# A change to a kernel

A Trainium2 kernel in raw Bass for eight cores. Each change is traced through the code before it is run; then its result is given, and at the end why.

## The inputs

From the reference program:

~~~python
kernel_name = 'mk_decoder_preln_d1_seqx_r4_e43b97'
~~~

The reference program's inputs, by name, type and shape, before any split over the cores:

~~~text
x: float32 [16, 112, 512]
ctx_2048: float32 [16, 375, 512]
mask_BxS2_ik0: int32 [16, 375]
L0_attn_Wq: float32 [512, 512]
L0_attn_Wk: float32 [512, 512]
L0_attn_Wv: float32 [512, 512]
L0_attn_Wo: float32 [512, 512]
L0_attn_Wdown: float32 [32, 32]
L0_attn_Wup: float32 [32, 32]
L0_xattn_Wq: float32 [512, 512]
L0_xattn_bq: float32 [512]
L0_xattn_Wk: float32 [512, 512]
L0_xattn_bk: float32 [512]
L0_xattn_Wv: float32 [512, 512]
L0_xattn_bv: float32 [512]
L0_xattn_Wo: float32 [512, 512]
L0_xattn_bo: float32 [512]
L0_xattn_ln_gamma: float32 [512]
L0_xattn_ln_beta: float32 [512]
L0_xattn_residual_scale: float32 []
L0_ffn_W1: float32 [2048, 512]
L0_ffn_W2: float32 [512, 2048]
L0_ffn_W3: float32 [2048, 512]
~~~

## The kernel

This version passes the check below. Parts that the changes do not touch are left out, as marked.

~~~python
import math
from contextlib import ExitStack
import concourse.bass as bass
from concourse import mybir
F32 = mybir.dt.float32
F32R = mybir.dt.float32r
I32 = mybir.dt.int32
ALU = mybir.AluOpType
ACT = mybir.ActivationFunctionType
AX_X = mybir.AxisListType.X
CORES = 8
B, T, D = 16, 112, 512
NB = B // CORES
S = 375
H, DH = 16, 32
F = 2048
P = 128
KC = D // P
HQ = P // DH
PT = NB * T
QT = HQ * T
KT = 3
KP = S // KT
SE = S + 1
EPS = 1e-5
SCALE = float(DH) ** -0.5
CLIP = 50.0
TOP, BOTTOM = math.exp(CLIP), math.exp(-CLIP)
HC = 256
CHUNKS = F // HC
FT = F // P
HSCALE = float(F) ** -0.5
W2T = 4
# ... lines 34 to 62 stand in the diff
    pe.matmul(out, w[0], m[0], start=start, stop=False)
    pe.matmul(out, w[0], m[1], start=False, stop=False)
# ... lines 65 to 80 stand in the diff
        home = {}
        cursor = [nc.sbuf_base]
        def sb(name, shape, dt=F32):
            home[name] = -(-cursor[0] // 32) * 32
            cursor[0] = home[name] + 4 * math.prod(shape[1:])
            return nc.alloc_sbuf_tensor_at(name, shape, dt, offset=home[name])
        def over(name, first, shape, dt=F32):
            return nc.alloc_sbuf_tensor_at(name, shape, dt, offset=home[first])
        def sem(name):
            return scope.enter_context(nc.semaphore(name))
        s = {n: sem(n) for n in SEMS}
        x_in = [sem(f"x_in_{j}") for j in range(NB)]
        arrived = {(n, h): sem(f"in_{n}_{h}") for n in SPLITS for h in range(2)}
        slots = [[sb(f"slot{n}_{part}", [P, KC * D], F32R) for part in ("hi", "lo")] for n in range(6)]
        raw = [sb(f"raw{n}", [P, KC * D]) for n in range(2)]
        x = sb("x", [T, NB, D])
        xn_rows = sb("xn", [P, NB * D])
# ... lines 98 to 115 stand in the diff
        bq, bk = sb("bq", [P, KC]), sb("bk", [P, KC])
        mask, maskf, bound = sb("mask", [KP, NB * KT], I32), sb("maskf", [KP, NB * KT]), sb("bound", [KP, NB * KT])
        rs, rs2 = sb("rs", [P, 1]), sb("rs2", [P, 1])
        st, mv = sb("st", [T, NB, 6]), sb("mv", [T, NB, 2])
        veps, rstd = sb("veps", [T, NB]), sb("rstd", [T, NB])
        yst, ymv, ysc = sb("yst", [T, NB, 6]), sb("ymv", [T, NB, 2]), sb("ysc", [T, NB, 4])
        mx, bias = sb("mx", [T, KC, HQ]), sb("bias", [T, KC, HQ])
# ... lines 123 to 129 stand in the diff
        e = work[0:T, 1024:1024 + 2 * QT].rearrange("t (b h q) -> t b h q", b=2, h=HQ)
        pt = work[0:T, 1920:1920 + 2 * QT].rearrange("t (b n) -> t b n", b=2)
        oraw = work[:, 2816:2816 + NB * QT].rearrange("p (j n) -> p j n", j=NB)
        e2 = work[0:KP, 0:2 * HQ * QT].rearrange("p (b h n) -> p b h n", b=2, h=HQ)
        rz = cross[:, KC * PT:KC * PT + NB * QT].rearrange("p (b h t) -> p b h t", b=2 * NB, h=2)
        on = cross[:, KC * PT + NB * QT:KC * PT + 2 * NB * QT].rearrange("p (b h t) -> p b h t", b=2 * NB, h=2)
        bo_row, ones_row = work[0:1, 4032:4032 + D], ones[0:1, :]
# ... lines 137 to 145 stand in the diff
        def context(n):
            return [part[:, 0:KC * SE].rearrange("p (c s) -> p c s", c=KC) for part in slots[SLOT[f"ctx{n}"]]]
# ... lines 148 to 154 stand in the diff
        def source(name):
            return {"wv": wv_raw, "ctx0": ctx0_raw}.get(name) if name in ("wv", "ctx0") else raw[STAGED.index(name) % 2][:]
        def halves(name, half):
            if name[:3] == "ctx":
                r = slice(2 * half, 2 * half + 2)
# ... lines 160 to 189 stand in the diff
                    elif name == "xo":
                        src = dram[name].rearrange("(h r) (m n) -> r h m n", h=HQ, m=KC)
                        dst = source(name).rearrange("p (h n) -> p h n", h=HQ)
                        hs_ = slice(2 * half, 2 * half + 2)
                        for mt in range(KC):
                            sp.dma_start(dst[DH * mt:DH * (mt + 1), hs_], src[:, hs_, mt]).then_inc(arrived[name, half], 16)
                        continue
                    else:
                        n = KC * D // 2
                        dst = source(name)[:, half * n:(half + 1) * n]
# ... lines 200 to 206 left out
            for g in range(HQ):
                r = slice(DH * g, DH * g + DH)
                sp.dma_start(down_bd[r, r], dram["wdown_t"]).then_inc(s["diag_in"], 16)
                sp.dma_start(up_bd[r, r], dram["wup"]).then_inc(s["diag_in"], 16)
            load("wv")
            load("ctx0")
            for dst, name in ((bq[:], "bq"), (bk[:], "bk"), (mask[:], "mask")):
# ... lines 214 to 220 stand in the diff
            for name in STAGED[3:]:
                load(name)
                if name == "xo":
                    sp.wait_ge(s["split_lo"], lo_count("ctx0", 1))
                    sp.dma_start(bo_row, dram["bo"]).then_inc(s["bo_in"], 16)
            for j in range(NB):
                sp.wait_ge(s["out_ready"], j + 1)
# ... lines 228 to 230 left out
        def _(pool):
# ... lines 232 to 239 left out
            def normalise(u):
                pool.wait_ge(s["rtotal_done"], u + 1)
                pool.tensor_tensor(e[:, u % 2], e[:, u % 2], rtotal[:, u % 2].unsqueeze(2).to_broadcast([T, HQ, T]),
                                   ALU.mult).then_inc(s["norm_done"], 1)
            def delta_scale(j):
                pool.wait_ge(s["yaggr_done"], j + 1)
                for step, (a, b, op) in enumerate(((ymv[:, j, 1:2], rs2[0:T], ALU.mult), (ysc[:, j, 0:1], eps[0:T, 0:1], ALU.add),
                                                   (ysc[:, j, 1:2], minus_half[0:T, 0:1], ALU.pow), (ysc[:, j, 2:3], rs[0:T], ALU.mult))):
                    if step:
                        pool.wait_ge(s["ysc_step"], 4 * j + step)
# ... lines 250 to 275 stand in the diff
            pool.memset(minus_half[:], -0.5).then_inc(s["consts_done"], 1)
            pool.memset(ones[:], 1.0).then_inc(s["consts_done"], 1)
            pool.wait_ge(s["consts_done"], 3)
            for j in range(NB):
                inverse_deviation(0, (j,))
            for part in bd:
                pool.memset(f32(part[:]), 0.0).then_inc(s["kbd_zeroed"], 1)
            for u in range(UNITS):
                normalise(u)
            inverse_deviation(1, range(NB))
            pool.wait_ge(s["wide_in"], 48)
# ... lines 287 to 318 stand in the diff
                    last = pe.transpose(out[:, c * T:(c + 1) * T], xn[:, j, c * P:(c + 1) * P], ident[0:T, 0:T])
                last.then_inc(s["xt_ready"], 1)
            def project(name, mts, out, ready, staged=False):
                w = weight(name)
                for o, mt in enumerate(mts):
                    for c in range(KC):
                        if staged and o == 0 and c % 2 == 0:
                            split_ready(name, c // 2)
                        last = three_pass(pe, out[:, o * PT:(o + 1) * PT], both(w, slice(None), c, slice(mt * P, (mt + 1) * P)),
                                          both(xt, slice(None), c), c == 0, c == KC - 1)
                last.then_inc(s[ready], 1)
            def rows(name, j, tokens, out, first=True):
                w = weight(name)
                for c in range(KC):
                    last = three_pass(pe, out, both(tokens, slice(None), c, slice(j * T, (j + 1) * T)), both(w, slice(None), c),
                                      first and c == 0, c == KC - 1)
                return last
            def context_keys(n, mt):
                w, ctx, out = weight("xk"), context(n), bank[4 + mt % 2]
                for c in range(KC):
                    last = three_pass(pe, out[:, 0:SE], both(w, slice(None), c, slice(mt * P, (mt + 1) * P)),
# ... lines 340 to 384 left out
            def cross_attend(s_):
                j, kt = s_ // KT, s_ % KT
                for h in range(HQ):
                    out = out_bank(j, h // 2)
                    pe.wait_ge(s["clip_done"], HQ * s_ + h + 1)
                    for sums in range(2):
                        at = (2 * sums + h % 2) * T
                        for mt in range(KC):
                            head = mt * HQ + h
                            w = ones[:, 0:DH] if sums else v2[:, j, kt, head * DH:(head + 1) * DH]
                            last = pe.matmul(out[DH * mt:DH * (mt + 1), at:at + T], w, e2[:, s_ % 2, h, mt * T:(mt + 1) * T],
                                             start=kt == 0 and at == 0, stop=kt == KT - 1, skip_group_check=True)
                last.then_inc(s["cav_ready"], 1)
            def cross_output(j, parts=range(KC)):
# ... lines 399 to 402 left out
                for c in parts:
                    pe.wait_ge(s["cot_lo"], 2 * j + c // 2 + 1)
                    last = three_pass(pe, out, both(xt, slice(None), c, slice(j * T, (j + 1) * T)), both(w, slice(None), c),
# ... lines 406 to 464 stand in the diff
            pe.wait_ge(s["xt_lo_done"], 2)
            project("wk", (0, 1), bank[0], "k_ready", staged=True)
            project("wk", (2, 3), bank[1], "k_ready")
            pe.wait_ge(s["diag_in"], 16 * 2 * HQ)
            pe.matmul(bank[5][:, 0:P], down_bd, down_bd, start=True, stop=True)
            pe.matmul(bank[5][:, P:2 * P], down_bd, up_bd, start=True, stop=True).then_inc(s["folds_ready"], 1)
# ... lines 471 to 539 left out
            for s_ in range(NB * KT):
# ... lines 541 to 543 left out
                if s_ == KT + 1:
                    split_ready("xo")
                    pe.wait_ge(s["bo_in"], 16)
                    cross_output(0)
            cross_attend(NB * KT - 1)
            transpose_x(2, 0, out_bank(0, 1))
# ... lines 550 to 572 stand in the diff
                for half in which:
# ... lines 574 to 583 stand in the diff
                act.activation(xt[0][:, :, j * T:(j + 1) * T], src[:, 0:QT].rearrange("p (c t) -> p c t", c=KC),
                               ACT.Copy).then_inc(s["xt_hi_done"], 1)
            def diagonal_hi(mts, src, done):
                for o, mt in enumerate(mts):
                    for g in range(HQ):
                        r = slice(DH * g, DH * (g + 1))
                        dst, part = bd[0][r, mt, :, g], src[r, o * PT:(o + 1) * PT].rearrange("p (j t) -> p j t", j=NB)
                        last = act.activation(dst, part, ACT.Copy)
# ... lines 592 to 599 left out
            def exp(u):
# ... lines 601 to 605 left out
                for h in range(HQ):
                    last = act.activation(e[:, u % 2, h], bank[u % 4][0:T, h * T:(h + 1) * T], ACT.Exp, bias=bias[:, mt, h:h + 1],
                                          scale=SCALE, accum_out=total[:, u % 2, h:h + 1])
# ... lines 609 to 621 left out
            def cross_exp(s_):
                if s_ >= 2:
                    act.wait_ge(s["cav_ready"], s_ - 1)
                for h in range(HQ):
                    act.wait_ge(s["cs_ready"], HQ * s_ + h + 1)
                    act.activation(e2[:, s_ % 2, h], bank[h][0:KP, 0:QT], ACT.Exp, scale=SCALE).then_inc(s["cexp_done"], 1)
            def cross_out_hi(j):
# ... lines 629 to 656 stand in the diff
            split_hi("wk", (1,))
            split_hi("wq")
            split_hi("wv")
            act.wait_ge(s["kbd_zeroed"], 2)
# ... lines 661 to 663 left out
            for half in range(2):
                act.wait_ge(s["q_ready"], half + 1)
                act.activation(qraw[:, 2 * half:2 * half + 2].rearrange("p c n -> p (c n)"), bank[2 + half][:, 0:2 * PT],
                               ACT.Copy).then_inc(s["qraw_done"], 1)
# ... lines 668 to 674 stand in the diff
            for half in range(2):
                act.wait_ge(s["qf_ready"], half + 1)
                act.activation(xt[0][:, 2 * half:2 * half + 2].rearrange("p c n -> p (c n)"), bank[6 + half][:, 0:2 * PT],
                               ACT.Copy).then_inc(s["q_hi_done"], 1)
            act.wait_ge(s["small_in"], 64)
# ... lines 680 to 707 left out
            for s_ in range(NB * KT):
                cross_exp(s_)
                if s_ == KT:
                    cross_out_hi(0)
                if s_ in CROSS_SPLITS:
# ... lines 713 to 750 stand in the diff
                    dve.bn_stats(st[:, j], x[:, j]).then_inc(s["stats_done"], 1)
                dve.wait_ge(s["stats_done"], n + 1)
                dve.memset(fence[:], 0.0)
                for j in rows_:
                    dve.bn_aggr(mv[:, j], st[:, j]).then_inc(s["aggr_done"], 1)
            def apply(r, rows_, ready):
                dve.wait_ge(s["rstd_done"], ready)
                for j in rows_:
                    dve.tensor_scalar(xn[:, j], x[:, j], mv[:, j, 0:1], rstd[:, j:j + 1], ALU.subtract, ALU.mult).then_inc(s["xn_done"], 1)
            def x_lo(r, j, src):
                dve.wait_ge(s["xt_hi_done"], NB * r + j + 1)
                dve.tensor_tensor(xt[1][:, :, j * T:(j + 1) * T], src[:, 0:QT].rearrange("p (c t) -> p c t", c=KC),
                                  f32(xt[0][:, :, j * T:(j + 1) * T]), ALU.subtract).then_inc(s["xt_lo_done"], 1)
            def diagonal_lo(mts, src, hi_done, done):
                dve.wait_ge(s[hi_done], mts[-1] + 1)
                for o, mt in enumerate(mts):
                    for g in range(HQ):
                        r = slice(DH * g, DH * (g + 1))
                        hi, lo = bd[0][r, mt, :, g], bd[1][r, mt, :, g]
                        part = src[r, o * PT:(o + 1) * PT].rearrange("p (j t) -> p j t", j=NB)
# ... lines 771 to 794 left out
                dve.tensor_tensor(x[:, j], src[0:T, :], x[:, j], ALU.add).then_inc(s["x1_done"], 1)
# ... lines 796 to 807 left out
            def cross_out_lo(j):
                for p in range(2):
                    dve.wait_ge(s["cot_hi"], 2 * j + p + 1)
                    part = slice(2 * p, 2 * p + 2), slice(j * T, (j + 1) * T)
# ... lines 812 to 819 left out
            def delta_gamma(j):
# ... lines 821 to 823 left out
                dve.scalar_tensor_tensor(out=xn[:, j], in0=out_bank(j, 0)[0:T, :], scalar=ymv[:, j, 0:1], in1=gamma,
                                         op0=ALU.subtract, op1=ALU.mult).then_inc(s["yg_done"], 1)
            def add_delta(j):
                dve.wait_ge(s["ysc_step"], 4 * j + 4)
                dve.wait_ge(s["yg_done"], j + 1)
                dve.wait_ge(s["xb_done"], j + 1)
                dve.memset(fence[:], 0.0)
# ... lines 831 to 865 stand in the diff
            for j in range(NB):
                dve.wait_ge(x_in[j], 16)
# ... lines 868 to 876 left out
            dve.wait_ge(s["folds_ready"], 1)
            dve.tensor_copy(fold_q[:], bank[5][:, 0:P]).then_inc(s["folds_done"], 1)
            dve.tensor_copy(fold_v[:], bank[5][:, P:2 * P]).then_inc(s["folds_done"], 1)
            for half in range(2):
# ... lines 881 to 888 stand in the diff
                                  f32(xt[0][:, 2 * half:2 * half + 2].rearrange("p c n -> p (c n)")), ALU.subtract).then_inc(s["q_lo_done"], 1)
            dve.wait_ge(s["small_in"], 64)
# ... lines 891 to 914 left out
            dve.tensor_copy(maskf[:], mask[:]).then_inc(s["mask_step"], 1)
            dve.wait_ge(s["mask_step"], 1)
            dve.tensor_scalar(bound[:], maskf[:], 0.5, TOP, ALU.is_gt, ALU.mult).then_inc(s["mask_step"], 1)
            dve.wait_ge(s["mask_step"], 2)
            dve.tensor_scalar(bound[:], bound[:], BOTTOM, None, ALU.add).then_inc(s["mask_step"], 1)
            dve.tensor_scalar(rs[:], rs[:], 0.0, 0.3, ALU.max, ALU.min).then_inc(s["rs_step"], 1)
            dve.wait_ge(s["rs_step"], 1)
            dve.tensor_tensor(rs2[:], rs[:], rs[:], ALU.mult).then_inc(s["rs_step"], 1)
# ... lines 923 to 935 left out
            dve.wait_ge(s["mask_step"], 3)
            for s_ in range(KT + 1):
                clip(s_)
                if s_ in CROSS_SPLITS:
                    split_lo(*CROSS_SPLITS[s_])
            cross_out(0)
            cross_out_lo(0)
# ... lines 943 to 948 stand in the diff
            cross_out(1)
# ... lines 950 to 989 stand in the diff
def layouts(i):
    import numpy as np
# ... lines 992 to 995 left out
    def hidden(w):
        return w.T.reshape(KC, P, CHUNKS, HC).transpose(2, 1, 0, 3).reshape(CHUNKS, P, KC * HC)
# ... lines 998 to 1029 left out
    dram = {n[3:]: nc.dram_tensor(n, a.shape, mybir.dt.from_np(a.dtype), kind="ExternalInput").ap() for n, a in cores[0].items()}
# ... lines 1031 to 1034 left out
~~~

## The check

Each version is built for the chip and then run in the instruction-level simulator with its race detector on. The run must end, and the outputs must be finite and agree with the reference within bounds. A version can fail by a data race, a semaphore race, a deadlock, NaN or inf, wrong values, a read of memory that it has not written, or a refusal by the build. The simulator fills memory that was never written with NaN and refuses most reads of bytes that still belong to an earlier tile.

## Change 1, to the kernel above

~~~diff
--- before.py
+++ after.py
@@ -34,29 +34,21 @@
 PIECES = FT // W2T
 UNITS = NB * KC
 TS = 4
-HSLOTS = 6
-GROUP = FT // 2
-FFN_STEPS = [("rows", 0), ("rows", 1), ("turn", 0), ("rows", 2), ("turn", 1), ("had", 0), ("had", 1), ("rows", 3), ("turn", 2),
-             ("had", 2), ("had", 3), ("up", 8), ("turn", 3), ("had", 4), ("had", 5), ("up", 9), ("had", 6), ("had", 7), ("up", 10),
-             ("had", 8), ("up", 11), ("had", 9), ("up", 12), ("had", 10), ("up", 13), ("had", 11), ("up", 14), ("had", 12),
-             ("up", 15), ("had", 13), ("down", 0), ("had", 14), ("down", 1), ("had", 15)] + [("down", n) for n in range(2, FT)]
-HIDDEN_ORDER = [f for step, n in FFN_STEPS for f in ((2 * n, 2 * n + 1) if step == "turn" else (n,) if step == "up" else ())]
-FFN_SPLITS = {("had", 1): "g0", ("had", 3): "g1", ("had", 7): "f6", ("had", 8): "f7", ("had", 12): "g2", ("had", 14): "g3"}
-FFN_SPLITS_LO = {("had", 1): "g0", ("up", 8): "g1", ("up", 10): "f6", ("up", 11): "f7", ("up", 14): "g2", ("down", 0): "g3"}
-FLY_AFTER = {("up", 9): (3, 4), ("up", 11): (7, 4), ("up", 12): (7, 8), ("up", 15): (11, 4)}
-GROUP_AFTER = {("up", 13): 0}
+ITEMS = [(j, c) for block in range(2) for j in range(NB) for c in range(TS * block, TS * block + TS)]
+LEVELS = [(width, j, n) for block in range(2) for j in range(NB)
+          for width, n in ((2, 2 * block), (2, 2 * block + 1), (4, block)) + ((8, 0),) * block]
+QUADS = (0, 2, 1, 3)
 CROSS_SPLITS = {0: ("f1", (0,)), 1: ("f1", (1,)), 2: ("f2", (0,)), 4: ("f2", (1,))}
 SLOT = {"wk": 0, "wq": 1, "wv": 2, "ctx0": 0, "xk": 4, "ctx1": 1, "xv": 5, "wo": 3, "xq": 4, "xo": 0,
-        "f0": 3, "f1": 1, "f2": 5, "f3": 4, "f4": 2, "f5": 0, "g0": 3, "g1": 1, "f6": 5, "f7": 4, "g2": 2, "g3": 0}
+        "f0": 3, "f1": 1, "f2": 5, "f3": 4, "f4": 2, "f5": 0, "f6": 3, "f7": 1, "g0": 5, "g1": 4, "g2": 2, "g3": 0}
 SPLITS = list(SLOT)
 STAGED = [n for n in SPLITS if n not in ("wv", "ctx0")]
-def on_pool(name, half):
-    return name[0] in "fg" and half == 1
 def hi_count(name, half):
     return 2 * SPLITS.index(name) + half + 1
 def lo_count(name, half):
-    done = [(n, h) for n in SPLITS for h in range(2) if on_pool(n, h) == on_pool(name, half)]
-    return done.index((name, half)) + 1
+    return hi_count(name, half)
+def level_count(width, j, n):
+    return 2 * LEVELS.index((width, j, n)) + 2
 def f32(ap):
     return ap.bitcast(F32)
 def three_pass(pe, out, w, m, start, stop):
@@ -65,16 +57,16 @@
     return pe.matmul(out, w[1], m[0], start=False, stop=stop)
 def both(pair, *index):
     return [part[index] for part in pair]
-SEMS = ("zeroed kbd_zeroed consts_done w2_step rows_ready rsilu_done rhf_done turned ident_in diag_in had_in small_in wide_in bo_in "
+SEMS = ("zeroed kbd_zeroed consts_done rows_ready rsilu_done rhf_done turned ht_done odd_done near_step ident_in diag_in had_in small_in wide_in bo_in "
         "stats_done aggr_done veps_done rstd_done xn_done xt_ready xt_hi_done xt_lo_done "
-        "folds_ready folds_done had_done split_hi split_lo pool_lo "
+        "folds_ready folds_done split_hi split_lo "
         "k_ready kbd_hi_done kbd_lo_done q_ready qraw_done qf_ready q_hi_done q_lo_done v_ready v_done "
         "ck_ready ck_done cv_ready cv_done "
         "sc_ready mx_done bias_done exp_done rtotal_done norm_done pt_ready pt_done av_ready oraw_done "
         "of_ready ot_hi_done ot_lo_done y1_ready x1_done "
         "cq_ready q2_done cs_ready clip_done cexp_done cav_ready "
         "rz_done on_done cot_hi cot_lo y2_ready ystats_done yaggr_done ysc_step yg_done xb_done x2_done "
-        "mask_step rs_step gate_ready up_ready silu_done hf_done h_hi_done h_lo_done hd_ready hd_done "
+        "mask_step rs_step hd_ready "
         "fly_step hid_hi_done hid_lo_done y3_ready out_ready out_done").split()
 def build(nc, dram):
     with ExitStack() as scope:
@@ -98,18 +90,16 @@
         xn = xn_rows[0:T, :].rearrange("t (j d) -> t j d", j=NB)
         xt = [sb(f"xt_{part}", [P, KC, PT], F32R) for part in ("hi", "lo")]
         bd = [sb(f"bd_{part}", [P, KC, NB, HQ, T], F32R) for part in ("hi", "lo")]
-        hs = [sb(f"hs_{part}", [P, KC * SE], F32R) for part in ("hi", "lo")]
-        keys = over("keys", "hs_hi", [P, NB * KC * SE])
+        keys = sb("keys", [P, NB * KC * SE])
         cross = over("cross", "bd_hi", [P, KC * PT + 2 * NB * QT])
         k2 = keys[:].rearrange("p (j c s) -> p j c s", j=NB, c=KC)
         q2 = cross[:, 0:KC * PT].rearrange("p (c n) -> p c n", c=KC)
         work = sb("work", [P, 7680])
         ident = sb("ident", [P, P])
-        had = sb("had", [P, P], F32R)
+        had = sb("had", [P, P])
         fold_q, fold_v = sb("fold_q", [P, P]), sb("fold_v", [P, P])
         gamma_beta = sb("gamma_beta", [P, 2 * D])
         gamma, beta = gamma_beta[0:T, 0:D], gamma_beta[0:T, D:2 * D]
-        w2_diff = [gamma_beta[:], xn_rows[:]]
         bv = sb("bv", [KP, D])
         ones = sb("ones", [KP, T])
         eps, minus_half = sb("eps", [P, NB]), sb("minus_half", [P, NB])
@@ -123,7 +113,7 @@
         total, rtotal = sb("total", [T, 2, HQ]), sb("rtotal", [T, 2, HQ])
         fence = sb("fence", [1, 1])
         bank = [scope.enter_context(nc.psum_tensor(f"bank{n}", [P, 512], F32)) for n in range(8)]
-        down_bd, up_bd, had_raw = work[:, 0:P], work[:, P:2 * P], work[:, 2 * P:3 * P]
+        down_bd, up_bd = work[:, 0:P], work[:, P:2 * P]
         ctx0_raw, wv_raw = work[:, 2816:2816 + KC * S], work[:, 4608:4608 + KC * D]
         v = work[0:T, 0:NB * D].rearrange("t (j d) -> t j d", j=NB)
         qraw = work[:, 1024:1024 + KC * PT].rearrange("p (c n) -> p c n", c=KC)
@@ -137,9 +127,8 @@
         v2 = work[0:KP, 4608:4608 + NB * KT * D].rearrange("p (j k d) -> p j k d", j=NB, k=KT)
         fly = [work[:, n * FT * PT:(n + 1) * FT * PT].rearrange("p (f t) -> p f t", f=FT) for n in range(2)]
         gs = work[:, 2 * FT * PT:2 * FT * PT + 2 * HC].rearrange("p (b t) -> p b t", b=2)
-        at = FT * PT - NB * TS * HC
-        rows_h = work[0:T, at:at + NB * TS * HC].rearrange("t (i n) -> t i n", n=HC)
-        hsplit = [part[:, 0:HSLOTS * PT].rearrange("p (b t) -> p b t", b=HSLOTS) for part in hs]
+        rows_h = keys[0:T, 0:4 * HC].rearrange("t (i n) -> t i n", n=HC)
+        ht = keys[:, 4 * HC:4 * HC + 2 * PT].rearrange("p (b n) -> p b n", b=2)
         hid = [part[:].rearrange("p c j h t -> p (c j h t)").rearrange("p (f t) -> p f t", f=FT) for part in bd]
         def weight(name):
             return [part[:].rearrange("p (c d) -> p c d", c=KC) for part in slots[SLOT[name]]]
@@ -148,7 +137,6 @@
         QUERY_BANK = (4, 5, 6, 7)
         def out_bank(j, pair):
             return bank[4 + 2 * j + pair]
-        GATE_BANK, UP_BANK = (2, 3), (0, 1)
         def chunk(c, which):
             n = KC * HC
             return [part[:, which * n:(which + 1) * n].rearrange("p (c d) -> p c d", c=KC) for part in slots[SLOT[f"f{c}"]]]
@@ -160,30 +148,26 @@
                 src = source(name)[:, 0:KC * S].rearrange("p (c s) -> p c s", c=KC)[:, r]
                 return [src] + [part[:, r, 0:S] for part in context(int(name[3]))]
             r = slice(half * KC * D // 2, (half + 1) * KC * D // 2)
-            src = w2_diff[int(name[1]) % 2] if name[0] == "g" and half else source(name)[:, r]
+            src = source(name)[:, r]
             return [src] + [part[:, r] for part in slots[SLOT[name]]]
         def slot_free(eng, name):
             for sem_name, value in {
                     "ctx0": (("k_ready", 2),), "ctx1": (("q_ready", 2),), "xq": (("ck_ready", 8),), "xo": (("cv_ready", 3),),
                     "f0": (("y1_ready", 2),), "f1": (("cv_ready", 6),), "f2": (("cv_ready", 6),), "f3": (("cq_ready", KC),),
-                    "f4": (("x1_done", 1),), "f5": (("y2_ready", 2),), "g0": (("rows_ready", TS + 1),), "g1": (("rows_ready", TS + 2),),
-                    "f6": (("rows_ready", TS + 3),), "f7": (("rows_ready", TS + 4),), "g2": (("up_ready", 2),), "g3": (("up_ready", 4),),
+                    "f4": (("x1_done", 1),), "f5": (("y2_ready", 2),), "f6": (("rows_ready", TS + 1),), "f7": (("rows_ready", TS + 2),),
+                    "g0": (("rows_ready", TS + 3),), "g1": (("rows_ready", TS + 4),),
+                    "g2": (("rows_ready", 3 * TS + 1),), "g3": (("rows_ready", 3 * TS + 2),),
             }.get(name, ()):
                 eng.wait_ge(s[sem_name], value)
-        GROUP_STEPS = 2 * (2 * 2 + 1)
-        def hidden_source(f):
-            return bank[6 + f % 2][:, 0:PT] if f < 2 * TS else fly[1][:, f]
         block = scope.enter_context(nc.Block())
         @block.sync
         def _(sp):
             def load(name):
                 before = STAGED[STAGED.index(name) - 2] if name in STAGED[2:] else None
                 for half in range(2):
-                    if before and before[0] == "g" and half == 1:
-                        sp.wait_ge(s["w2_step"], 2 * int(before[1]) + 2)
-                    elif before:
+                    if before:
                         for h in range(2) if before[:3] == "ctx" or name[:3] == "ctx" else (half,):
-                            sp.wait_ge(s["pool_lo" if on_pool(before, h) else "split_lo"], lo_count(before, h))
+                            sp.wait_ge(s["split_lo"], lo_count(before, h))
                     if name[:3] == "ctx":
                         n = KC * S // 2
                         dst = source(name)[:, half * n:(half + 1) * n]
@@ -214,7 +198,7 @@
                 sp.dma_start(dst, dram[name]).then_inc(s["small_in"], 16)
             sp.dma_start(rs[:], dram["rs"].to_broadcast([P, 1])).then_inc(s["small_in"], 16)
             load("xk")
-            sp.dma_start(had_raw, dram["had"]).then_inc(s["had_in"], 16)
+            sp.dma_start(had[:], dram["had"]).then_inc(s["had_in"], 16)
             sp.dma_start(gamma, dram["gamma"].to_broadcast([T, D])).then_inc(s["wide_in"], 16)
             sp.dma_start(beta, dram["beta"].to_broadcast([T, D])).then_inc(s["wide_in"], 16)
             sp.dma_start(bv[:], dram["bv"].to_broadcast([KP, D])).then_inc(s["wide_in"], 16)
@@ -250,26 +234,6 @@
                     pool.tensor_tensor(ysc[:, j, step:step + 1], a, b, op).then_inc(s["ysc_step"], 1)
             def add_beta(j):
                 pool.tensor_tensor(x[:, j], x[:, j], beta, ALU.add).then_inc(s["xb_done"], 1)
-            def split_lo(name, parts=(0, 1)):
-                pool.wait_ge(s["split_hi"], hi_count(name, 1))
-                n = KC * D // 4
-                r = slice(parts[0] * n, (parts[-1] + 1) * n)
-                src, hi, lo = (a[:, r] for a in halves(name, 1))
-                last = pool.tensor_tensor(lo, src, f32(hi), ALU.subtract)
-                if parts[-1]:
-                    last.then_inc(s["pool_lo"], 1)
-            def w2_stage(p):
-                name = f"g{p}"
-                for half in range(2):
-                    pool.wait_ge(arrived[name, half], 16)
-                if p >= 2:
-                    pool.wait_ge(s["pool_lo"], lo_count(f"g{p - 2}", 1))
-                    pool.wait_ge(s["split_lo"], lo_count(f"g{p - 2}", 0))
-                n = KC * D // 2
-                a, b = source(name)[:, 0:n], source(name)[:, n:2 * n]
-                pool.tensor_tensor(w2_diff[p % 2], a, b, ALU.subtract).then_inc(s["w2_step"], 1)
-                pool.wait_ge(s["w2_step"], 2 * p + 1)
-                pool.tensor_tensor(a, a, b, ALU.add).then_inc(s["w2_step"], 1)
             pool.memset(down_bd, 0.0).then_inc(s["zeroed"], 1)
             pool.memset(up_bd, 0.0).then_inc(s["zeroed"], 1)
             pool.memset(eps[:], EPS).then_inc(s["consts_done"], 1)
@@ -287,32 +251,15 @@
             pool.wait_ge(s["xn_done"], 4)
             for j in range(NB):
                 add_beta(j)
-            split_lo("f0")
-            split_lo("f1")
             delta_scale(0)
             inverse_deviation(2, (0,))
-            split_lo("f2")
             delta_scale(1)
-            split_lo("f3", (0,))
             inverse_deviation(2, (1,))
-            split_lo("f3", (1,))
-            split_lo("f4")
-            split_lo("f5")
-            pool.wait_ge(s["x2_done"], NB)
-            pool.wait_ge(s["xt_ready"], 3 * NB)
-            for p in range(0, PIECES, 2):
-                w2_stage(p)
-                w2_stage(p + 1)
-                split_lo(f"g{p}")
-                split_lo(f"g{p + 1}")
-                if p == 0:
-                    split_lo("f6")
-                    split_lo("f7")
         @block.tensor
         def _(pe):
             def split_ready(name, half=None):
                 for h in range(2) if half is None else (half,):
-                    pe.wait_ge(s["pool_lo" if on_pool(name, h) else "split_lo"], lo_count(name, h))
+                    pe.wait_ge(s["split_lo"], lo_count(name, h))
             def transpose_x(r, j, out):
                 pe.wait_ge(s["xn_done"], NB * r + j + 1)
                 for c in range(KC):
@@ -406,59 +353,38 @@
                                       False, c == KC - 1)
                 if KC - 1 in parts:
                     last.then_inc(s["y2_ready"], 1)
-            def up_rows(j, c):
-                i = TS * j + c
-                if i >= 4:
-                    pe.wait_ge(s["rhf_done"], i - 3)
+            def up_rows(p):
+                j, c = ITEMS[p]
+                if p >= 4:
+                    pe.wait_ge(s["rhf_done"], p - 3)
                 for which in range(2):
                     split_ready(f"f{c}", which)
                     w = chunk(c, which)
                     for kc in range(KC):
-                        last = three_pass(pe, bank[i % 4][0:T, which * HC:(which + 1) * HC], both(xt, slice(None), kc, slice(j * T, (j + 1) * T)),
+                        last = three_pass(pe, bank[p % 4][0:T, which * HC:(which + 1) * HC], both(xt, slice(None), kc, slice(j * T, (j + 1) * T)),
                                           both(w, slice(None), kc), kc == 0, kc == KC - 1)
                 last.then_inc(s["rows_ready"], 1)
-            def turn(c):
+            def turn(p):
+                pe.wait_ge(s["rhf_done"], p + 1)
+                if p >= 2:
+                    pe.wait_ge(s["near_step"], 2 * (p - 1))
                 for t in range(2):
-                    f = 2 * c + t
-                    if f >= 2:
-                        pe.wait_ge(s["h_lo_done"], HIDDEN_ORDER.index(f - 2) + 1)
-                    for j in range(NB):
-                        pe.wait_ge(s["rhf_done"], TS * j + c + 1)
-                        last = pe.transpose(bank[6 + f % 2][:, j * T:(j + 1) * T], rows_h[:, TS * j + c, t * P:(t + 1) * P], ident[0:T, 0:T])
-                    last.then_inc(s["turned"], 1)
-            def up(f):
-                c, t, n = f // 2, f % 2, f - 2 * TS
-                for which, (ready, read) in enumerate((("gate_ready", "silu_done"), ("up_ready", "hf_done"))):
-                    out = GATE_BANK[f % 2] if which == 0 else UP_BANK[f % 2]
-                    if n >= 2:
-                        pe.wait_ge(s[read], n - 1)
-                    else:
-                        pe.wait_ge(s["rhf_done"], (2 * TS - 1 + n, 2 * TS - 3 + n)[which])
-                    if t == 0:
-                        split_ready(f"f{c}", which)
-                    w = chunk(c, which)
-                    for kc in range(KC):
-                        last = three_pass(pe, bank[out][:, 0:PT], both(w, slice(None), kc, slice(t * P, (t + 1) * P)),
-                                          both(xt, slice(None), kc), kc == 0, kc == KC - 1)
-                    last.then_inc(s[ready], 1)
-            def hadamard(f):
-                pe.wait_ge(s["h_lo_done"], HIDDEN_ORDER.index(f) + 1)
-                if f >= 2:
-                    pe.wait_ge(s["hd_done"], f - 1)
-                out = bank[4 + f % 2][:, 0:PT]
-                pe.matmul(out, had[:], hsplit[0][:, f % HSLOTS], start=True, stop=False)
-                pe.matmul(out, had[:], hsplit[1][:, f % HSLOTS], start=False, stop=True).then_inc(s["hd_ready"], 1)
-            def down(f):
-                pe.wait_ge(s["hid_lo_done"], f // 2 + 1)
-                group, t = f // GROUP, f % GROUP
-                name = f"g{t // 2}"
-                split_ready(name, group)
-                at = group * 2 * D + t % 2 * D
-                for j in range(NB):
+                    last = pe.transpose(bank[4 + p % 2][:, t * T:(t + 1) * T], rows_h[:, p % 4, t * P:(t + 1) * P], ident[0:T, 0:T])
+                last.then_inc(s["turned"], 1)
+            def hadamard(p):
+                pe.wait_ge(s["ht_done"], p + 1)
+                pe.matmul(bank[4 + p % 2][:, PT:2 * PT], had[:], ht[:, p % 2], start=True, stop=True).then_inc(s["hd_ready"], 1)
+            def down(j, quad):
+                pe.wait_ge(s["hid_lo_done"], KC * j + QUADS.index(quad) + 1)
+                for f in range(4 * quad, 4 * quad + 4):
+                    group, t = f // 8, f % 8
+                    name = f"g{t // 2}"
+                    split_ready(name, group)
+                    at = group * 2 * D + t % 2 * D
                     last = three_pass(pe, bank[6 + j][0:T, :], both(hid, slice(None), f, slice(j * T, (j + 1) * T)),
                                       [part[:, at:at + D] for part in slots[SLOT[name]]], f == 0, f == FT - 1)
-                    if f == FT - 1:
-                        last.then_inc(s["y3_ready"], 1)
+                if quad == QUADS[-1]:
+                    last.then_inc(s["y3_ready"], 1)
             pe.wait_ge(s["ident_in"], 16)
             for j in range(NB):
                 transpose_x(0, j, bank[6 + j])
@@ -550,23 +476,27 @@
             cross_output(1)
             pe.wait_ge(s["cexp_done"], HQ * NB * KT)
             pe.wait_ge(s["xt_lo_done"], 5)
-            for c in range(TS):
-                up_rows(0, c)
-                if c == TS - 2:
+            pe.wait_ge(s["had_in"], 16)
+            for p in range(len(ITEMS)):
+                if p == TS:
+                    pe.wait_ge(s["xt_lo_done"], 6)
+                up_rows(p)
+                if p >= 1:
+                    turn(p - 1)
+                if p >= 2:
+                    hadamard(p - 2)
+                if p == TS - 2:
                     transpose_x(2, 1, out_bank(1, 1))
-            pe.wait_ge(s["xt_lo_done"], 6)
-            pe.wait_ge(s["had_done"], 1)
-            for step, n in FFN_STEPS:
-                if step == "rows":
-                    up_rows(1, n)
-                elif step == "turn":
-                    turn(n)
-                elif step == "up":
-                    up(n)
-                elif step == "had":
-                    hadamard(n)
-                else:
-                    down(n)
+            last = len(ITEMS) - 1
+            down(0, QUADS[0])
+            turn(last)
+            hadamard(last - 1)
+            down(0, QUADS[1])
+            hadamard(last)
+            down(0, QUADS[2])
+            down(0, QUADS[3])
+            for quad in QUADS:
+                down(1, quad)
         @block.scalar
         def _(act):
             def split_hi(name, which=(0, 1)):
@@ -574,10 +504,7 @@
                     if half == 0:
                         slot_free(act, name)
                     src, hi, _ = halves(name, half)
-                    if name[0] == "g":
-                        act.wait_ge(s["w2_step"], 2 * int(name[1]) + 2)
-                    else:
-                        act.wait_ge(arrived[name, half], 16 * KC if name == "xo" else 16)
+                    act.wait_ge(arrived[name, half], 16 * KC if name == "xo" else 16)
                     act.activation(hi, src, ACT.Copy).then_inc(s["split_hi"], 1)
             def x_hi(r, j, src):
                 act.wait_ge(s["xt_ready"], NB * r + j + 1)
@@ -629,28 +556,25 @@
                 for p in range(2):
                     act.wait_ge(s["on_done"], 2 * j + p + 1)
                     act.activation(xt[0][:, 2 * p:2 * p + 2, j * T:(j + 1) * T], on[:, 2 * j + p], ACT.Copy).then_inc(s["cot_hi"], 1)
-            def rows_gate(i):
-                act.wait_ge(s["rows_ready"], i + 1)
-                if i >= 2:
-                    act.wait_ge(s["rhf_done"], i - 1)
-                act.activation(gs[0:T, i % 2], bank[i % 4][0:T, 0:HC], ACT.Silu).then_inc(s["rsilu_done"], 1)
-            def gate(f):
-                n = f - 2 * TS
-                act.wait_ge(s["gate_ready"], n + 1)
-                act.wait_ge(s["hf_done"], n - 1) if n >= 2 else act.wait_ge(s["rhf_done"], 2 * TS - 1 + n)
-                act.activation(gs[:, f % 2, 0:PT], bank[GATE_BANK[f % 2]][:, 0:PT], ACT.Silu).then_inc(s["silu_done"], 1)
-            def h_hi(f):
-                act.wait_ge(s["turned"], f + 1) if f < 2 * TS else act.wait_ge(s["hf_done"], f - 2 * TS + 1)
-                if f >= HSLOTS:
-                    act.wait_ge(s["hd_ready"], f - HSLOTS + 1)
-                act.activation(hsplit[0][:, f % HSLOTS], hidden_source(f), ACT.Copy).then_inc(s["h_hi_done"], 1)
-            def transformed(f):
-                act.wait_ge(s["hd_ready"], f + 1)
-                act.activation(fly[0][:, f], bank[4 + f % 2][:, 0:PT], ACT.Copy, scale=HSCALE).then_inc(s["hd_done"], 1)
-            def hidden_hi(group):
-                act.wait_ge(s["fly_step"], GROUP_STEPS * (group + 1))
-                for f in range(group * GROUP, (group + 1) * GROUP, 2):
-                    act.activation(hid[0][:, f:f + 2], fly[1][:, f:f + 2], ACT.Copy).then_inc(s["hid_hi_done"], 1)
+            def rows_gate(p):
+                act.wait_ge(s["rows_ready"], p + 1)
+                if p >= 2:
+                    act.wait_ge(s["rhf_done"], p - 1)
+                act.activation(gs[0:T, p % 2], bank[p % 4][0:T, 0:HC], ACT.Silu).then_inc(s["rsilu_done"], 1)
+            def turned(p):
+                act.wait_ge(s["turned"], p + 1)
+                if p >= 2:
+                    act.wait_ge(s["hd_ready"], p - 1)
+                act.activation(ht[:, p % 2], bank[4 + p % 2][:, 0:PT], ACT.Copy).then_inc(s["ht_done"], 1)
+            def odd(p):
+                j, c = ITEMS[p]
+                act.wait_ge(s["hd_ready"], p + 1)
+                act.activation(fly[1][:, 2 * c + 1, j * T:(j + 1) * T], bank[4 + p % 2][:, PT + T:2 * PT], ACT.Copy).then_inc(s["odd_done"], 1)
+            def hidden_hi(j):
+                act.wait_ge(s["fly_step"], level_count(8, j, 0))
+                for quad in QUADS:
+                    part = slice(4 * quad, 4 * quad + 4), slice(j * T, (j + 1) * T)
+                    act.activation(hid[0][:, part[0], part[1]], fly[1][:, part[0], part[1]], ACT.Copy).then_inc(s["hid_hi_done"], 1)
             split_hi("wk", (0,))
             for j in range(NB):
                 x_hi(0, j, bank[6 + j])
@@ -668,7 +592,6 @@
             split_hi("ctx0")
             split_hi("xk")
             act.wait_ge(s["folds_done"], 2)
-            act.wait_ge(s["had_done"], 1)
             for j in range(NB):
                 act.wait_ge(s["v_ready"], j + 1)
                 act.activation(v[:, j], bank[4 + j][0:T, :], ACT.Copy).then_inc(s["v_done"], 1)
@@ -713,38 +636,30 @@
                     split_hi(*CROSS_SPLITS[s_])
             x_hi(2, 0, out_bank(0, 1))
             cross_out_hi(1)
-            split_hi("f3")
-            for c in range(TS):
-                rows_gate(c)
-                if c == 0:
-                    split_hi("f4")
-                if c == TS - 2:
+            splits = {0: "f3", 1: "f4", 3: "f5", 5: "f6", 6: "f7", 9: "g0", 10: "g1", 14: "g2", 15: "g3"}
+            for p in range(len(ITEMS)):
+                rows_gate(p)
+                if p >= 1:
+                    turned(p - 1)
+                if p >= 2:
+                    odd(p - 2)
+                if p == 2:
                     x_hi(2, 1, out_bank(1, 1))
-            split_hi("f5")
-            for step, n in FFN_STEPS:
-                if step == "rows":
-                    rows_gate(TS + n)
-                elif step == "turn":
-                    h_hi(2 * n)
-                    h_hi(2 * n + 1)
-                elif step == "had":
-                    transformed(n)
-                elif step == "up":
-                    gate(n)
-                    h_hi(n)
-                if (step, n) in FFN_SPLITS:
-                    split_hi(FFN_SPLITS[step, n])
-                if (step, n) in GROUP_AFTER:
-                    hidden_hi(GROUP_AFTER[step, n])
+                if p == 14:
+                    hidden_hi(0)
+                if p in splits:
+                    split_hi(splits[p])
+            odd(len(ITEMS) - 2)
+            turned(len(ITEMS) - 1)
+            odd(len(ITEMS) - 1)
             hidden_hi(1)
         @block.vector
         def _(dve):
             def split_lo(name, which=(0, 1)):
                 for half in which:
-                    if not on_pool(name, half):
-                        src, hi, lo = halves(name, half)
-                        dve.wait_ge(s["split_hi"], hi_count(name, half))
-                        dve.tensor_tensor(lo, src, f32(hi), ALU.subtract).then_inc(s["split_lo"], 1)
+                    src, hi, lo = halves(name, half)
+                    dve.wait_ge(s["split_hi"], hi_count(name, half))
+                    dve.tensor_tensor(lo, src, f32(hi), ALU.subtract).then_inc(s["split_lo"], 1)
             def statistics(r, rows_):
                 for j in rows_:
                     n = NB * r + j
@@ -831,35 +746,34 @@
                 dve.scalar_tensor_tensor(out=x[:, j], in0=xn[:, j], scalar=ysc[:, j, 3:4], in1=x[:, j],
                                          op0=ALU.mult, op1=ALU.add).then_inc(s["x2_done"], 1)
                 dve.wait_ge(s["x2_done"], j + 1)
-            def rows_hidden(i):
-                dve.wait_ge(s["rsilu_done"], i + 1)
-                dve.tensor_tensor(rows_h[:, i], gs[0:T, i % 2], bank[i % 4][0:T, HC:2 * HC], ALU.mult).then_inc(s["rhf_done"], 1)
-            def hidden(f):
-                n = f - 2 * TS
-                dve.wait_ge(s["silu_done"], n + 1)
-                dve.wait_ge(s["up_ready"], n + 1)
-                dve.tensor_tensor(fly[1][:, f], gs[:, f % 2, 0:PT], bank[UP_BANK[f % 2]][:, 0:PT], ALU.mult).then_inc(s["hf_done"], 1)
-            def h_lo(f):
-                dve.wait_ge(s["h_hi_done"], HIDDEN_ORDER.index(f) + 1)
-                dve.tensor_tensor(hsplit[1][:, f % HSLOTS], hidden_source(f), f32(hsplit[0][:, f % HSLOTS]), ALU.subtract).then_inc(s["h_lo_done"], 1)
-            steps = [0]
-            def butterfly(a, first, count, stride):
-                src, dst = (fly[n][:, first:first + count].rearrange("p (g two s) t -> p g two (s t)", two=2, s=stride) for n in (a, 1 - a))
-                dve.wait_ge(s["fly_step"], steps[0]) if steps[0] else None
-                dve.tensor_tensor(dst[:, :, 0], src[:, :, 0], src[:, :, 1], ALU.add).then_inc(s["fly_step"], 1)
-                dve.tensor_tensor(dst[:, :, 1], src[:, :, 0], src[:, :, 1], ALU.subtract).then_inc(s["fly_step"], 1)
-                steps[0] += 2
-            def butterflies(f, count):
-                if count == 4:
-                    dve.wait_ge(s["hd_done"], f + 1)
-                    butterfly(0, f - 3, 4, 1)
-                    butterfly(1, f - 3, 4, 2)
-                else:
-                    butterfly(0, f - 7, 8, 4)
-            def hidden_lo(group):
-                for f in range(group * GROUP, (group + 1) * GROUP, 2):
-                    dve.wait_ge(s["hid_hi_done"], f // 2 + 1)
-                    dve.tensor_tensor(hid[1][:, f:f + 2], fly[1][:, f:f + 2], f32(hid[0][:, f:f + 2]), ALU.subtract).then_inc(s["hid_lo_done"], 1)
+            def rows_hidden(p):
+                dve.wait_ge(s["rsilu_done"], p + 1)
+                if p >= 4:
+                    dve.wait_ge(s["turned"], p - 3)
+                dve.scalar_tensor_tensor(out=rows_h[:, p % 4], in0=bank[p % 4][0:T, HC:2 * HC], scalar=HSCALE, in1=gs[0:T, p % 2],
+                                         op0=ALU.mult, op1=ALU.mult).then_inc(s["rhf_done"], 1)
+            def near(p):
+                j, c = ITEMS[p]
+                a, b = bank[4 + p % 2][:, PT:PT + T], fly[1][:, 2 * c + 1, j * T:(j + 1) * T]
+                dve.wait_ge(s["odd_done"], p + 1)
+                dve.tensor_tensor(fly[0][:, 2 * c, j * T:(j + 1) * T], a, b, ALU.add).then_inc(s["near_step"], 1)
+                dve.tensor_tensor(fly[0][:, 2 * c + 1, j * T:(j + 1) * T], a, b, ALU.subtract).then_inc(s["near_step"], 1)
+            def level(width, j, n):
+                before = LEVELS.index((width, j, n))
+                f = slice(2 * width * n, 2 * width * (n + 1))
+                src, dst = (fly[i][:, f, j * T:(j + 1) * T].rearrange("p (two s) t -> p two s t", two=2) for i in ((0, 1) if width != 4 else (1, 0)))
+                if width == 2:
+                    dve.wait_ge(s["near_step"], 2 * ITEMS.index((j, 2 * n + 1)) + 2)
+                if before:
+                    dve.wait_ge(s["fly_step"], 2 * before)
+                dve.tensor_tensor(dst[:, 0], src[:, 0], src[:, 1], ALU.add).then_inc(s["fly_step"], 1)
+                dve.tensor_tensor(dst[:, 1], src[:, 0], src[:, 1], ALU.subtract).then_inc(s["fly_step"], 1)
+            def hidden_lo(j):
+                for i, quad in enumerate(QUADS):
+                    part = slice(4 * quad, 4 * quad + 4), slice(j * T, (j + 1) * T)
+                    dve.wait_ge(s["hid_hi_done"], KC * j + i + 1)
+                    dve.tensor_tensor(hid[1][:, part[0], part[1]], fly[1][:, part[0], part[1]], f32(hid[0][:, part[0], part[1]]),
+                                      ALU.subtract).then_inc(s["hid_lo_done"], 1)
             def add_ffn(j):
                 dve.wait_ge(s["y3_ready"], j + 1)
                 dve.tensor_tensor(x[:, j], bank[6 + j][0:T, :], x[:, j], ALU.add).then_inc(s["out_ready"], 1)
@@ -881,8 +795,6 @@
                 diagonal_lo((2 * half, 2 * half + 1), bank[half], "kbd_hi_done", "kbd_lo_done")
             split_lo("ctx0")
             split_lo("xk")
-            dve.wait_ge(s["had_in"], 16)
-            dve.tensor_copy(had[:], had_raw).then_inc(s["had_done"], 1)
             for half in range(2):
                 dve.wait_ge(s["q_hi_done"], half + 1)
                 dve.tensor_tensor(xt[1][:, 2 * half:2 * half + 2].rearrange("p c n -> p (c n)"), bank[6 + half][:, 0:2 * PT],
@@ -943,6 +855,7 @@
             clip(KT + 1)
             delta_statistics(0)
             clip(KT + 2)
+            split_lo(*CROSS_SPLITS[KT + 1])
             delta_gamma(0)
             add_delta(0)
             statistics(2, (0,))
@@ -950,40 +863,39 @@
             apply(2, (0,), 4)
             x_lo(2, 0, out_bank(0, 1))
             cross_out_lo(1)
+            rows_hidden(0)
             split_lo("f3")
             delta_statistics(1)
             delta_gamma(1)
             add_delta(1)
             statistics(2, (1,))
-            rows_hidden(0)
+            rows_hidden(1)
             apply(2, (1,), 5)
-            rows_hidden(1)
             split_lo("f4")
-            rows_hidden(2)
-            x_lo(2, 1, out_bank(1, 1))
-            rows_hidden(TS - 1)
-            split_lo("f5")
-            late = []
-            for step, n in FFN_STEPS:
-                if step == "rows":
-                    rows_hidden(TS + n)
-                elif step == "turn":
-                    for f in late + [2 * n, 2 * n + 1]:
-                        h_lo(f)
-                    late = []
-                elif step == "up":
-                    hidden(n)
-                    for f in late + [n] * (n == FT - 1):
-                        h_lo(f)
-                    late = [n]
-                if (step, n) in FFN_SPLITS_LO:
-                    split_lo(FFN_SPLITS_LO[step, n])
-                if (step, n) in FLY_AFTER:
-                    butterflies(*FLY_AFTER[step, n])
-                if (step, n) in GROUP_AFTER:
-                    hidden_lo(GROUP_AFTER[step, n])
-            butterflies(FT - 1, 4)
-            butterflies(FT - 1, 8)
+            splits = {3: "f5", 5: "f6", 6: "f7", 9: "g0", 10: "g1"}
+            def flies(p):
+                near(p)
+                j, c = ITEMS[p]
+                if c % 2:
+                    level(2, j, c // 2)
+                if c % 4 == 3:
+                    level(4, j, c // 4)
+                if c == CHUNKS - 1:
+                    level(8, j, 0)
+            for p in range(2, len(ITEMS)):
+                rows_hidden(p)
+                if p == 2:
+                    x_lo(2, 1, out_bank(1, 1))
+                flies(p - 2)
+                if p in splits:
+                    split_lo(splits[p])
+                if p == 14:
+                    hidden_lo(0)
+                    split_lo("g2", (0,))
+            split_lo("g2", (1,))
+            split_lo("g3")
+            flies(len(ITEMS) - 2)
+            flies(len(ITEMS) - 1)
             hidden_lo(1)
             for j in range(NB):
                 add_ffn(j)
~~~

### Trace

1. Hunks in order.
- Constants: `ITEMS`, `LEVELS`, `QUADS` replace the step lists; `SLOT` reorders f6, f7 before g0..g3; `lo_count` equals `hi_count`.
- Semaphores: `ht_done`, `odd_done`, `near_step` added; `pool_lo`, `w2_step`, `had_done`, `hf_done` and others dropped.
- SBUF: `hs` is gone, `keys` is its own buffer; `had` becomes F32 and loads directly; `rows_h` and `ht` lie in `keys`.
- `halves`, `slot_free` and `load` lose the w2 cases.
- Pool loses its splits and `w2_stage`.
- PE: new `up_rows`, `turn`, `hadamard`, `down` on banks 0-3, 4-5, 6-7.
- ACT: `turned`, `odd`, `hidden_hi`. DVE: `near`, `level`, `hidden_lo`, and every low split.

2. Space and shapes. The old hs pair held 2 * 4 * 376 words, and `keys` holds 2 * 4 * 376 = 3008 words, so nothing grows. `rows_h` takes columns 0..1023 and `ht` 1024..1471, both inside. `hid` is 4*2*4*112 = 3584 = 16*224 columns. In `work`, fly0 is 0..3583, fly1 3584..7167, gs 7168..7679, ending at 7680.

3. Do the new tenants of `keys` overwrite k2 while PE reads it? DVE issues `rows_hidden(0)` after `rsilu_done` 1, which follows `rows_ready` 1. PE reaches `up_rows(0)` after `pe.wait_ge(s["cexp_done"], HQ * NB * KT)`, and all score matmuls precede those exps. The same chain covers `ht`, and e2, v2 and bo_row under fly0, fly1 and gs, since the cross matmuls come earlier on PE, whose matmuls complete in order by the Trainium skill's page "TensorE: Matmul & The Clock Gate".

4. Operands. `had` and `ht` are both F32 in one fp32 matmul, 224 columns into columns 224..447 of a bank. The had DMA carries the dtype through, and PE waits `had_in` 16. `rows_hidden` has in0 in PSUM and in1 in SBUF; `near` has one PSUM operand; all start at partition 0. The removed ACT wait on `had_done` protected had_raw inside v's area; that area no longer holds had, and the folds are still protected by `folds_done`.

5. Does DVE now produce every low half, in `SPLITS` order? f1 goes at s_ 0 and 1 and f2 half 0 at s_ 2; the loop stops at s_ = 3, so f2 half 1 needs the added `split_lo(*CROSS_SPLITS[KT + 1])`, with KT+1 = 4 giving ("f2", (1,)). Then f3, f4, f5, f6, f7, g0, g1, g2 half 0, g2 half 1, g3. The order matches. The f0 call stands in left-out lines.

6. Slot reuse. ITEMS: p 0-3 are j0 c0-3, 4-7 j1 c0-3, 8-11 j0 c4-7, 12-15 j1 c4-7. f0 is last read at p=4, f6 waits 5. f1 at p=5, f7 waits 6. f2 at 6, g0 waits 7. f3 at 7, g1 waits 8. f4 at 12, g2 waits 13. f5 at 13, g3 waits 14. Each wait equals the last reader's count.

7. Banks 4 and 5. First trip: `turn(0)` writes bank 4, last read by `delta_gamma(0)`, whose `yg_done` is awaited in `add_delta(0)` before `rows_hidden(0)`; `turn` waits `rhf_done` 1. `turn(1)` writes bank 5, last read by `x_lo(2,0)`, covered by `xt_lo_done` 5. Middle, p=6: `turn(6)` waits `near_step` 10, which is near(4) complete, and near(4) waited for `odd_done` 5, so ACT and DVE have both left bank 4. `hadamard(6)` waits `ht_done` 7, the end of ACT's read. `near(6)` waits odd(6), so ACT and DVE reads of one bank do not meet. The PSUM page of the Trainium skill makes even read against read an error; here the two are chained.

8. Banks 0-3 and rings. `up_rows(p)` waits `rhf_done` p-3, releasing bank p%4 after item p-4; `rows_hidden` reads only after `rsilu_done`. `rows_h` slot p%4 waits `turned` p-3, which is turn(p-4) done. gs waits `rhf_done` p-1. `ht` waits `hd_ready` p-1, which is hadamard(p-2). The second `start=True` in a bank clears bits only after the first group has finished, so no sum is lost.

9. Butterflies. For c, `odd` puts block 2c+1 in fly1, and `near` writes a+b and a-b into fly0 at 2c, 2c+1. Width 2 maps fly0 to fly1, width 4 fly1 to fly0, width 8 fly0 to fly1. `hidden_hi` reads fly1. Could `level(2)` overwrite an odd block still needed? It waits `near_step` for both items, so those are consumed. DVE issues levels in LEVELS order: 2, 2, 4 for each j, then 2, 2, 4, 8. Each waits `2 * before`, closing same-engine read-after-write. Width 8 for j0 is index 9, count 20; for j1 index 13, count 28. HSCALE is applied once, in `rows_hidden`. The old code folded the last level into W2 as a+b and a-b; now the raw halves meet an explicit width-8 level, which is the same algebra.

10. Early progress. ACT at p=2 needs turn(1), hence rows_hidden(1), which DVE reaches after f3's split, `add_delta(1)` and `statistics`; none waits on item 2. PE's `transpose_x(2, 1)` after hadamard(0) needs `xn_done` 6 from `apply(2, (1,), 5)`, right after rows_hidden(1). Then x_hi, x_lo, and p=4 waits `xt_lo_done` 6. No cycle appears.

11. Tail progress. ACT at p=14 runs odd(12), then `hidden_hi(0)`, waiting count 20 from flies(11), which DVE does at p=13 with odd(11) already issued. DVE then does `hidden_lo(0)` and g2 half 0, which ACT splits at p=14. PE's first `down` needs only g0, g1 and one hidden quad. turn(15) waits `rhf_done` 16 and `near_step` 28 (near(13), DVE at p=15). hadamard(14) needs turned(14), ACT at p=15. Then odd(14), turned(15), hadamard(15), odd(15). DVE's g2 and g3 splits before flies(14) need ACT splits of p=14 and 15, whose loads wait on g0 and g1. Everything resolves.

12. Down. Quad order 0, 2, 1, 3: f=0 first with start, f=15 last with stop, bank 6+j alone. Blocks 0-3 use g0, g1 half 0; 8-11 half 1; 4-7 and 12-15 use g2, g3. Is bank 6 free? Its last reader, `delta_gamma(1)`, precedes rows_hidden(1); bank 7's, `x_lo(2,1)`, is behind `xt_lo_done` 6. `hid` overlays cross, whose last reader `cross_out_lo(1)` precedes the level chain.

13. Weighing. No fault was found in the printed lines. The riskiest access is `turn(p)` writing bank 4+p%2 while item p-2 is still read there; `pe.wait_ge(s["near_step"], 2 * (p - 1))` closes it. The forecast is a pass, with the remaining doubt in left-out lines.

Verdict before the run: it passes the check (chance of passing: 88 in 100).

### Result

The version passed the check. It also gave the right result on a Trainium2 chip.

## Why change 1 passed

A near version deadlocked:

~~~text
DeadlockException: Deadlock detected!
simulate(): machine quiescent with 19 timeline(s) still parked — deadlock:
  Core 0: PE is stuck at I-1804 (Matmult, kernel.py:55): split_lo (Sem127) is 43 and must be >= 44. Everything found on this core that adds to it has run; DVE I-2813 (TensorTensor, kernel.py:662) is the last in program order.
  Core 0: DVE is stuck at I-2839 (TensorTensor, kernel.py:779): y3_ready (Sem180) is 0 and must be >= 1. PE I-1810 (Matmult, kernel.py:57) would add 1, but comes 5 instructions after I-1804,
~~~

From that version to this one:

~~~diff
--- before.py
+++ after.py
@@ -856,4 +856,5 @@
             delta_statistics(0)
             clip(KT + 2)
+            split_lo(*CROSS_SPLITS[KT + 1])
             delta_gamma(0)
             add_delta(0)
~~~

The change moves every low split to DVE and makes `lo_count` return `hi_count`, so each weight half must be split exactly once, in `SPLITS` order. `SPLITS` holds 22 names, so the last count, g3 half 1, is 44.

The place where this breaks most easily is f2 half 1. Its entry is `4: ("f2", (1,))`, but the DVE loop `for s_ in range(KT + 1)` stops at 3. In the old kernel that half was Pool's, through `split_lo("f2")`, and `on_pool` kept it out of DVE's count, so DVE's loop never had to reach it. Both are removed. The added `split_lo(*CROSS_SPLITS[KT + 1])` supplies it as count 26.

The near version lacks only that line. Its message has `split_lo` at 43 with 44 required and every increment already run. The waiting matmul is likely the first of f = 14 in `down(0, 3)`, the first user of g3 half 1. DVE then waits in `add_ffn` for `y3_ready`, which that same `down` would give.

Before the stop, the count 26 that stands for f2 half 1 would have been met by f3's first half, so `up_rows` could read an f2 low part that was never split (not run as a separate fault). The rule comes from the code; the message confirms the missing increment.

The trace in hindsight. The forecast was right. Step 5 decided it: it ran the loop to s_ = 3 and named the added call as the one that supplies f2 half 1. Step 13 ranks bank reuse in `turn` as the riskiest access. That closure holds too, but the near run shows the split count was the tighter place. One detail is false: step 1 has `slot_free` lose w2 cases, but it keeps its entries for g0 to g3 with new waits, as step 6 itself uses; the forecast did not rest on it.

Step 5 rested on left-out lines for the f0 call; the pass settles that, because a missing call would again leave the count short of 44. The pass and the chip result also settle the doubt of step 13 about left-out lines for these inputs.

To carry over. When work counted by position on one semaphore moves from two engines to one, list every call that increments it, including those in a loop that ends before its table does, and compare the total with the largest wait.
